# Pairwise embedding-field dot products feeding a three-layer network for 512 samples

A Trainium2 kernel in raw Bass, and a series of changes to it. Each change is traced through the code, then its result is given.

The gpsimd queue gathers embedding rows of the 27 largest tables, while the other 23 fields are picked by PE matmuls of one-hot vectors with tables split into `hi` and `lo`; the vector engine masks the picks and PE folds them into sums that the scalar engine places in `xt`. Sixteen steps of 32 samples follow: PE transposes a gathered block into `tr` where the step needs a new one, the scalar engine lays the step's part out in `xt`, and the scalar and vector engines spread it into a block-diagonal `bd`. PE multiplies `xt` by `bd` into two alternating halves of `gram`, and both engines copy the wanted pairs into `z`. Seven chunks of steps then pass through `top1`, `turn`, `relu_h1`, `top2` and `last`, threaded between later steps by the `middle` and `after` tables. Each engine runs its own program, and counted semaphores order every hand-over and every reuse of a buffer.

## The inputs

The reference program's inputs, by name, type and shape:

~~~text
dense_ctx: float32 [512, 16]
ids: int32 [512, 50]
tbl_0: float32 [1250, 16]
tbl_1: float32 [125000, 16]
tbl_2: float32 [12500, 16]
tbl_3: float32 [12500, 16]
tbl_4: float32 [12500, 16]
tbl_5: float32 [125000, 16]
tbl_6: float32 [125000, 16]
tbl_7: float32 [12500, 16]
tbl_8: float32 [1000, 16]
tbl_9: float32 [1250, 16]
tbl_10: float32 [1250, 16]
tbl_11: float32 [125000, 16]
tbl_12: float32 [1250, 16]
tbl_13: float32 [1000, 16]
tbl_14: float32 [1000, 16]
tbl_15: float32 [12500, 16]
tbl_16: float32 [125000, 16]
tbl_17: float32 [1250, 16]
tbl_18: float32 [12500, 16]
tbl_19: float32 [125000, 16]
tbl_20: float32 [1000, 16]
tbl_21: float32 [125000, 16]
tbl_22: float32 [1250, 16]
tbl_23: float32 [1250, 16]
tbl_24: float32 [125000, 16]
tbl_25: float32 [1250, 16]
tbl_26: float32 [12500, 16]
tbl_27: float32 [125000, 16]
tbl_28: float32 [125000, 16]
tbl_29: float32 [1250, 16]
tbl_30: float32 [125000, 16]
tbl_31: float32 [12500, 16]
tbl_32: float32 [125000, 16]
tbl_33: float32 [125000, 16]
tbl_34: float32 [1250, 16]
tbl_35: float32 [125000, 16]
tbl_36: float32 [1000, 16]
tbl_37: float32 [1000, 16]
tbl_38: float32 [12500, 16]
tbl_39: float32 [12500, 16]
tbl_40: float32 [12500, 16]
tbl_41: float32 [12500, 16]
tbl_42: float32 [1000, 16]
tbl_43: float32 [1250, 16]
tbl_44: float32 [1000, 16]
tbl_45: float32 [1250, 16]
tbl_46: float32 [1000, 16]
tbl_47: float32 [1250, 16]
tbl_48: float32 [1000, 16]
tbl_49: float32 [12500, 16]
W_top1: float32 [1241, 512]
b_top1: float32 [512]
W_top2: float32 [512, 256]
b_top2: float32 [256]
W_top3: float32 [256, 1]
~~~

## The kernel

This version passes the check below.

~~~python
import numpy as np
import concourse.bass as bass
from concourse import mybir
from contextlib import ExitStack
P = 128
FIELDS, DIM, BATCH = 50, 16, 512
GROUPS = P // DIM
LOWER = 5
LOCALS = BATCH // GROUPS
STEP = 4
STEPS = LOCALS // STEP
PER_STEP = STEP * GROUPS
GATHERED = 27
PICKED = FIELDS - GATHERED
LOW = 8
SHORT, LONG = 1000, 1250
SHORTS = 10
LONGS = PICKED - SHORTS
TABS = PICKED + LONGS
QUAD = 32
PER = 6
BATCHES = [range(g, min(g + PER, PICKED)) for g in range(0, PICKED, PER)]
LAST_ROWS = STEP * GATHERED
BLOCKS = -(-(STEPS - 1) * LAST_ROWS // P) + 1
BLOCK_OF = [-(-(k + 1) * LAST_ROWS // P) - 1 for k in range(STEPS - 1)] + [BLOCKS - 1]
AHEAD = 11
H1, H2 = 512, 256
MS = H1 // P
K1 = 13
SETS = {"A": (0, 13), "B": (13, 26), "C": (26, 39), "D": (39, 50)}
LEFT = list(range(0, 50)) + list(range(0, 13))
RIGHT = list(range(13, 50)) + list(range(26, 50))
RCOL = 64
BANDS = {"A": (0, LEFT[0:39]), "D": (39, LEFT[39:63]),
         "B": (RCOL, RIGHT[0:37]), "C": (RCOL + 37, RIGHT[37:61])}
NL, NR = len(LEFT), len(RIGHT)
COLS = 13
WL, WR = 24, 26
SPARE = 125
CHUNKS = [range(0, 4), range(4, 8), range(8, 11), range(11, 13), range(13, 14), range(14, 15), range(15, 16)]
TAB_PARTS = [slice(0, 9), slice(9, PICKED), slice(PICKED, TABS)]
def field_order(sizes):
    order = sorted(range(len(sizes)), key=lambda f: (-sizes[f], f))
    return order[:GATHERED] + sorted(order[GATHERED:], key=lambda f: (sizes[f], f))
def w1_rows(order):
    pair, n = {}, 0
    for i in range(FIELDS):
        for j in range(i + 1, FIELDS):
            pair[(i, j)] = n
            n += 1
    rows = np.full((P, K1), -1, np.int64)
    for name, (lo, hi) in SETS.items():
        first, members = BANDS[name]
        for c in range(hi - lo):
            for r, m in enumerate(members):
                a, b = order[m], order[lo + c]
                key = (min(a, b), max(a, b))
                if key in pair:
                    rows[first + r, c] = pair.pop(key)
    assert not pair
    for k in range(DIM + 1):
        rows[SPARE + k % 3, k // 3] = n + k
    return rows
C_ID, C_FOLD, C_MASK, C_Q, C_QB, C_H, C_ALL = 0, 128, 192, 200, 202, 204, 205
def constants():
    c = np.zeros((P, C_ALL), np.float32)
    p = np.arange(P)
    c[:, C_ID:C_ID + P] = np.eye(P)
    for odd in range(2):
        c[p, C_FOLD + QUAD * odd + DIM * odd + p % DIM] = 1
    c[p, C_MASK + p // DIM] = 1
    c[:, C_Q], c[:, C_Q + 1] = p, -p
    c[:, C_QB], c[:, C_QB + 1] = P + p % QUAD, -(P + p % QUAD)
    c[:, C_H] = p // DIM
    return c
def build(nc, table, idx, offs, picked_ids, tabs_in, const_in, rest_in, zrow_in, corner_in, w1_in, w2_in, b2_in,
          w3_in, scratch, out):
    fp32, f32r = mybir.dt.float32, mybir.dt.float32r
    i32, u8 = mybir.dt.int32, mybir.dt.uint8
    ALU, ACT, AX = mybir.AluOpType, mybir.ActivationFunctionType, mybir.AxisListType
    with ExitStack() as ctx:
        def sb(name, shape, dt=fp32):
            return ctx.enter_context(nc.sbuf_tensor(name, shape, dt))
        def ps(name, shape):
            return ctx.enter_context(nc.psum_tensor(name, shape, fp32))
        def sem(name):
            return ctx.enter_context(nc.semaphore(name))
        ids = sb("ids", [P, BLOCKS * GROUPS], i32)
        off = sb("off", [P, BLOCKS * GROUPS], i32)
        rows = sb("rows", [P, BLOCKS * GROUPS], i32)
        emb = sb("emb", [P, BLOCKS, GROUPS * DIM])
        const = sb("const", [P, C_ALL])
        NF = PICKED * BATCH // P
        pid = sb("pid", [P, NF], i32)
        qh32 = sb("qh32", [P, 2, NF], i32)
        qh8 = sb("qh8", [P, 2, NF], u8)
        QB = -(-LONGS // 4)
        qb = sb("qb", [P, QB, BATCH], u8)
        w1 = sb("w1", [P, K1, H1])
        qh = w1[:, :, :].rearrange("p k n -> p (k n)").bitcast(u8)[:, 0:2 * PICKED * BATCH]
        qh = qh.rearrange("p (a f b) -> p a f b", a=2, b=BATCH)
        hi = sb("hi", [P, TABS, P], f32r)
        lo = sb("lo", [P, TABS, P], f32r)
        NOH, NMK = 4, 2 * PER
        onehot = sb("onehot", [P, NOH, BATCH], f32r)
        onehot_b = sb("onehot_b", [P, 2, BATCH], f32r)
        apart = sb("apart", [P, 2, BATCH])
        masked = sb("masked", [P, NMK, BATCH])
        flat = sb("flat", [P, (BLOCKS - 1) * P])
        xt = sb("xt", [P, STEPS, STEP, P])
        NBD = 2
        bd = sb("bd", [P, NBD, GROUPS, STEP, FIELDS])
        z = sb("z", [P, K1, BATCH])
        w2 = sb("w2", [P, MS, H2])
        b2 = sb("b2", [P, H2])
        w3 = sb("w3", [P, H2])
        h1 = sb("h1", [P, H1])
        h1s = sb("h1s", [P, MS, 64])
        h1t = sb("h1t", [P, MS, P])
        h2 = sb("h2", [P, H2])
        h2w = sb("h2w", [P, H2])
        y = sb("y", [P, len(CHUNKS)])
        tabs = z[:, :, :].rearrange("p k b -> p (k b)")[:, 0:TABS * P].rearrange("p (g x) -> p g x", x=P)
        tr = ps("tr", [P, P])
        gram = ps("gram", [P, 2, STEP, 256])
        h1p = ps("h1p", [P, H1])
        h1tp = ps("h1tp", [P, MS, P])
        h2p = ps("h2p", [P, 512])
        pick = gram[:, :, :, :].rearrange("p a b n -> p (a b n)").rearrange("p (s n) -> p s n", n=BATCH)
        sums = [h1p[:, :], h1tp[:, :, :].rearrange("p m b -> p (m b)"), h2p[:, :], h1p[:, :]]
        ids_here, rows_ready = sem("ids_here"), sem("rows_ready")
        const_here, pid_here = sem("const_here"), sem("pid_here")
        tabs_here = [sem(f"tabs_here{i}") for i in range(3)]
        split, qh_ready, scratch_ready = sem("split"), sem("qh_ready"), sem("scratch_ready")
        qh_here = [sem(f"qh_here{i}") for i in range(len(BATCHES))]
        qb_here = sem("qb_here")
        hi_ready, lo_ready = sem("hi_ready"), sem("lo_ready")
        even_ready, odd_ready, onehot_b_ready = sem("even_ready"), sem("odd_ready"), sem("onehot_b_ready")
        apart_ready = sem("apart_ready")
        picked, masked_ready = sem("picked"), sem("masked_ready")
        summed, small_ready = sem("summed"), sem("small_ready")
        rest_here, w1_here, w2_here = sem("rest_here"), sem("w1_here"), sem("w2_here")
        gathered = [sem(f"gathered{j}") for j in range(BLOCKS)]
        turned, flat_ready, xt_ready = sem("turned"), sem("flat_ready"), sem("xt_ready")
        bd_low, bd_high, h1_added = sem("bd_low"), sem("bd_high"), sem("h1_added")
        gram_ready, z_d, z_c, z_a, z_b = [sem(n) for n in ("gram_ready", "z_d", "z_c", "z_a", "z_b")]
        h1_ready, h1_copied, h1_turned, h1t_ready = sem("h1_ready"), sem("h1_copied"), sem("h1_turned"), sem("h1t_ready")
        h2_ready, h2_biased, y_ready, stored = sem("h2_ready"), sem("h2_biased"), sem("y_ready"), sem("stored")
        block = ctx.enter_context(nc.Block())
        def samples(c):
            return len(CHUNKS[c]) * PER_STEP
        def gram_at(first, n, k, width, at, cols):
            v = gram[first:first + n, k % 2, :, 0:GROUPS * width]
            return v.rearrange("p b (o j) -> p b o j", j=width)[:, :, :, at:at + cols]
        def z_at(first, n, k, cols):
            v = z[first:first + n, 0:cols, k * PER_STEP:(k + 1) * PER_STEP]
            return v.rearrange("p c (b o) -> p b o c", o=GROUPS)
        @block.gpsimd
        def _(pool):
            pool.wait_ge(rows_ready, 1)
            for k in range(BLOCKS):
                for o in range(GROUPS):
                    n = k * GROUPS + o
                    pool.indirect_dma_start(
                        out=emb[:, k, o * DIM:(o + 1) * DIM], out_offset=None, in_=table[:, :],
                        in_offset=bass.IndirectOffsetOnAxis(ap=rows[:, n:n + 1], axis=0)).then_inc(gathered[k], 16)
        @block.sync
        def _(sp):
            sp.dma_start(ids[:, :], idx).then_inc(ids_here, 16)
            sp.dma_start(off[:, :], offs).then_inc(ids_here, 16)
            sp.wait_ge(qh_ready, 1)
            sp.dma_start(scratch.rearrange("a (p x) -> p a x", p=P), qh8[:, :, :]).then_inc(scratch_ready, 16)
            sp.wait_ge(scratch_ready, 16)
            fields = scratch.rearrange("a (f b) -> a f b", b=BATCH)
            for i, f in enumerate(BATCHES):
                f = slice(f[0], f[-1] + 1)
                sp.dma_start(qh[:, :, f, :], fields[:, f, :].partition_broadcast(P)).then_inc(qh_here[i], 16)
                if i < 2:
                    sp.dma_start(tabs[:, TAB_PARTS[i + 1], :], tabs_in[:, TAB_PARTS[i + 1], :]).then_inc(tabs_here[i + 1], 16)
                if i == 0:
                    for j in range(P // QUAD):
                        own = fields[0, SHORTS + j:PICKED:4, :]
                        sp.dma_start(qb[QUAD * j:QUAD * (j + 1), 0:own.shape[0], :],
                                     own.partition_broadcast(QUAD)).then_inc(qb_here, 16)
            sp.wait_ge(lo_ready, 3)
            sp.dma_start(z[SPARE:P, :, :], rest_in).then_inc(rest_here, 16)
            sp.dma_start(z[NL:NL + 1, :, :], zrow_in).then_inc(rest_here, 16)
            sp.dma_start(z[39:NL, 11:13, :], corner_in).then_inc(rest_here, 16)
            sp.dma_start(w2[:, :, :], w2_in).then_inc(w2_here, 16)
            sp.dma_start(b2[:, :], b2_in.partition_broadcast(P)).then_inc(w2_here, 16)
            sp.dma_start(w3[:, :], w3_in.partition_broadcast(P)).then_inc(w2_here, 16)
            sp.wait_ge(masked_ready, PICKED)
            for part in (slice(0, 4), slice(4, 8), slice(8, K1)):
                sp.dma_start(w1[:, part, :], w1_in[:, part, :]).then_inc(w1_here, 16)
            for c, steps in enumerate(CHUNKS):
                sp.wait_ge(y_ready, c + 1)
                at = steps[0] * PER_STEP
                sp.dma_start(out[at:at + samples(c), :], y[0:samples(c), c:c + 1]).then_inc(stored, 16)
            sp.wait_ge(stored, 16 * len(CHUNKS))
        @block.tensor
        def _(pe):
            def pick_rows(g):
                pe.wait_ge(odd_ready if g % 2 else even_ready, g // 2 + 1)
                pe.wait_ge(lo_ready, 1 if g < 9 else 2 if g < SHORTS else 3)
                if g >= 4:
                    pe.wait_ge(masked_ready, g - 3)
                terms = [(hi, g, onehot[:, g % NOH, :]), (lo, g, onehot[:, g % NOH, :])]
                if g >= SHORTS:
                    b = g - SHORTS
                    pe.wait_ge(onehot_b_ready, b // 4 + 1)
                    terms += [(hi, PICKED + b, onehot_b[:, b // 4 % 2, :]), (lo, PICKED + b, onehot_b[:, b // 4 % 2, :])]
                for i, (part, at, moving) in enumerate(terms):
                    mm = nc.tensor.matmul(pick[:, g % 4, :], part[:, at, :], moving,
                                          start=i == 0, stop=i == len(terms) - 1)
                mm.then_inc(picked, 1)
            def add_up(t):
                n = len(BATCHES[t])
                pe.wait_ge(masked_ready, BATCHES[t][-1] + 1)
                if t == 3:
                    pe.wait_ge(small_ready, 1)
                first = t % 2 * PER
                for odd in range(2):
                    for j in range(GROUPS // 2):
                        o = 2 * j + odd
                        mm = nc.tensor.matmul(
                            sums[t][QUAD * j:QUAD * (j + 1), 0:n * LOCALS],
                            const[:, C_FOLD + QUAD * odd:C_FOLD + QUAD * (odd + 1)],
                            masked[:, first:first + n, o * LOCALS:(o + 1) * LOCALS], start=odd == 0, stop=odd == 1)
                mm.then_inc(summed, 1)
            def top1(c, blocks):
                n = samples(c)
                at = CHUNKS[c][0] * PER_STEP
                if blocks[0] == 0:
                    pe.wait_ge(z_a, CHUNKS[c][-1] + 1)
                    pe.wait_ge(z_b, CHUNKS[c][-1] + 1)
                    if c:
                        pe.wait_ge(h1_copied, c)
                    else:
                        pe.wait_ge(w1_here, 48)
                        pe.wait_ge(rest_here, 48)
                ways = P // n
                for k in blocks:
                    w = k % ways
                    mm = nc.tensor.matmul(h1p[n * w:n * (w + 1), :], z[:, k, at:at + n], w1[:, k, :],
                                          start=k < ways, stop=k + ways >= K1)
                if blocks[-1] == K1 - 1:
                    mm.then_inc(h1_ready, 1)
            def turn(c):
                pe.wait_ge(h1_copied, c + 1)
                if c:
                    pe.wait_ge(h1t_ready, c)
                for m in range(MS):
                    mm = nc.tensor.transpose(h1tp[:, m, :], h1[:, m * P:(m + 1) * P], const[:, C_ID:C_ID + P])
                mm.then_inc(h1_turned, 1)
            def top2(c):
                n = samples(c)
                if c == 0:
                    pe.wait_ge(w2_here, 48)
                else:
                    pe.wait_ge(h2_biased, c)
                pe.wait_ge(h1t_ready, c + 1)
                for m in range(MS):
                    mm = nc.tensor.matmul(h2p[0:n, 0:H2], h1t[:, m, 0:n], w2[:, m, :], start=m == 0, stop=m == MS - 1)
                mm.then_inc(h2_ready, 1)
            def turn_step(k):
                j = BLOCK_OF[k]
                if k and j == BLOCK_OF[k - 1]:
                    return
                pe.wait_ge(gathered[j], 16 * GROUPS)
                if j:
                    pe.wait_ge(flat_ready, j)
                nc.tensor.transpose(tr[:, :], emb[:, j, :], const[:, C_ID:C_ID + P]).then_inc(turned, 1)
            def multiply(k):
                pe.wait_ge(bd_low, k + 1)
                pe.wait_ge(bd_high, k + 1)
                if k >= 2:
                    pe.wait_ge(z_a, k - 1)
                    pe.wait_ge(z_b, k - 1)
                for b in range(STEP):
                    nc.tensor.matmul(gram[0:NL, k % 2, b, 0:GROUPS * WL], xt[:, k, b, 0:NL],
                                     bd[:, k % NBD, :, b, FIELDS - WL:FIELDS], start=True, stop=True)
                    mm = nc.tensor.matmul(gram[RCOL:RCOL + NR, k % 2, b, 0:GROUPS * WR], xt[:, k, b, RCOL:RCOL + NR],
                                          bd[:, k % NBD, :, b, 0:WR], start=True, stop=True)
                mm.then_inc(gram_ready, 1)
            pe.wait_ge(const_here, 16)
            for g in range(PICKED):
                pick_rows(g)
                if g % PER == 1 and g > PER:
                    add_up(g // PER - 1)
            add_up(len(BATCHES) - 1)
            middle = {7: [(turn, 0)], 11: [(turn, 1)], 13: [(turn, 2), (top1, 3, range(K1))],
                      14: [(top1, 4, range(K1))], 15: [(top1, 5, range(K1))]}
            after = {4: [(top1, 0, range(0, 5))], 5: [(top1, 0, range(5, 9))], 6: [(top1, 0, range(9, K1))],
                     7: [(top2, 0)],
                     8: [(top1, 1, range(0, 5))], 9: [(top1, 1, range(5, 9))], 10: [(top1, 1, range(9, K1))],
                     11: [(top2, 1), (top1, 2, range(0, 5))], 12: [(top1, 2, range(5, K1))],
                     13: [(top2, 2), (turn, 3), (top2, 3)], 14: [(turn, 4), (top2, 4)],
                     15: [(turn, 5), (top1, 6, range(K1)), (top2, 5), (turn, 6), (top2, 6)]}
            turn_step(0)
            for k in range(STEPS):
                if k > AHEAD:
                    turn_step(k)
                elif k < AHEAD:
                    turn_step(k + 1)
                for stage, *what in middle.get(k, []):
                    stage(*what)
                multiply(k)
                for stage, *what in after.get(k, []):
                    stage(*what)
        @block.scalar
        def _(act):
            act.dma_start(pid[:, :], picked_ids).then_inc(pid_here, 16)
            act.dma_start(const[:, :], const_in).then_inc(const_here, 16)
            act.dma_start(tabs[:, TAB_PARTS[0], :], tabs_in[:, TAB_PARTS[0], :]).then_inc(tabs_here[0], 16)
            def tables(i):
                act.wait_ge(tabs_here[i], 16)
                nc.scalar.copy(hi[:, TAB_PARTS[i], :], tabs[:, TAB_PARTS[i], :]).then_inc(hi_ready, 1)
            made = []
            def one_hot(dst, q, minus, ready):
                n, i = dst.shape[0], len(made)
                if i >= 2:
                    act.wait_ge(*made[i - 2])
                nc.scalar.activation(apart[0:n, i % 2, :], q, ACT.Abs, bias=const[0:n, minus:minus + 1]).then_inc(apart_ready, 1)
                act.wait_ge(apart_ready, i + 1)
                nc.scalar.activation(dst, apart[0:n, i % 2, :], ACT.Relu, bias=1.0, scale=-1.0).then_inc(ready, 1)
                made.append((ready, 1 + sum(m[0] is ready for m in made)))
            def place_sums(t):
                act.wait_ge(summed, t + 1)
                n, at = len(BATCHES[t]), BATCHES[t][0]
                src = sums[t][:, 0:n * LOCALS].rearrange("p (f b) -> p b f", b=LOCALS)
                for to in (GATHERED, RCOL + GATHERED - 13, RCOL + 37 + GATHERED - 26):
                    dst = xt[:, :, :, to + at:to + at + n].rearrange("p k b f -> p (k b) f")
                    cp = nc.scalar.copy(dst, src)
                cp.then_inc(small_ready, 1)
            tables(0)
            act.wait_ge(const_here, 16)
            for g in range(0, PICKED, 2):
                if g % PER == 0:
                    act.wait_ge(qh_here[g // PER], 16)
                if g in (2, 4):
                    tables(g // 2)
                if g >= SHORTS and (g - SHORTS) % 4 == 0:
                    b = (g - SHORTS) // 4
                    if b == 0:
                        act.wait_ge(qb_here, 64)
                    if b >= 2:
                        act.wait_ge(picked, SHORTS + 4 * (b - 1))
                    n = QUAD * min(4, LONGS - 4 * b)
                    one_hot(onehot_b[0:n, b % 2, :], qb[0:n, b, :], C_QB + 1, onehot_b_ready)
                if g >= NOH:
                    act.wait_ge(picked, g - NOH + 1)
                one_hot(onehot[:, g % NOH, :], qh[:, 0, g, :], C_Q + 1, even_ready)
                if g % PER == 4 and g > PER:
                    place_sums(g // PER - 1)
            for t in range(len(BATCHES)):
                if PER * (t + 1) + 4 >= PICKED:
                    place_sums(t)
            def lay_out(k):
                j = BLOCK_OF[k]
                new = k == 0 or j > BLOCK_OF[k - 1]
                if new:
                    act.wait_ge(turned, j + 1)
                if j < BLOCKS - 1:
                    if new:
                        nc.scalar.copy(flat[:, j * P:(j + 1) * P], tr[:, :]).then_inc(flat_ready, 1)
                    act.wait_ge(flat_ready, j + 1)
                    src = flat[:, k * LAST_ROWS:(k + 1) * LAST_ROWS]
                else:
                    src = tr[:, 0:LAST_ROWS]
                src = src.rearrange("p (b f) -> p b f", f=GATHERED)
                for at, n, to in ((0, GATHERED, 0), (0, 13, 50), (13, GATHERED - 13, RCOL), (26, GATHERED - 26, RCOL + 37)):
                    cp = nc.scalar.copy(xt[:, k, :, to:to + n], src[:, :, at:at + n])
                cp.then_inc(xt_ready, 1)
                if k >= NBD:
                    act.wait_ge(gram_ready, k - NBD + 1)
                act.wait_ge(xt_ready, k + 1)
                for o in range(LOWER, GROUPS):
                    cp = nc.scalar.mul(bd[:, k % NBD, o, :, :], xt[:, k, :, COLS:COLS + FIELDS],
                                       const[:, C_MASK + o:C_MASK + o + 1])
                cp.then_inc(bd_high, 1)
            def copy_h1(c):
                act.wait_ge(h1_ready, c + 1)
                if c:
                    act.wait_ge(h1_turned, c)
                nc.scalar.copy(h1[:, :], h1p[:, :]).then_inc(h1_copied, 1)
            middle = {13: 3, 14: 4, 15: 5}
            after = {6: 0, 10: 1, 12: 2, 15: 6}
            lay_out(0)
            for k in range(STEPS):
                if k > AHEAD:
                    lay_out(k)
                elif k < AHEAD:
                    lay_out(k + 1)
                if k in middle:
                    copy_h1(middle[k])
                act.wait_ge(gram_ready, k + 1)
                nc.scalar.copy(z_at(96, RCOL + NR - 96, k, COLS),
                               gram_at(96, RCOL + NR - 96, k, WR, COLS, COLS)).then_inc(z_c, 1)
                act.wait_ge(z_d, k + 1)
                nc.scalar.copy(z_at(0, 39, k, COLS), gram_at(0, 39, k, WL, 11, COLS)).then_inc(z_a, 1)
                if k in after:
                    copy_h1(after[k])
        @block.vector
        def _(dve):
            dve.wait_ge(ids_here, 32)
            nc.vector.tensor_tensor(rows[:, :], ids[:, :], off[:, :], ALU.add).then_inc(rows_ready, 1)
            dve.wait_ge(pid_here, 16)
            nc.vector.tensor_scalar(qh32[:, 0, :], pid[:, :], 3, None, ALU.logical_shift_right).then_inc(split, 1)
            nc.vector.tensor_scalar(qh32[:, 1, :], pid[:, :], LOW - 1, None, ALU.bitwise_and).then_inc(split, 1)
            dve.wait_ge(split, 2)
            nc.vector.tensor_copy(qh8[:, :, :], qh32[:, :, :]).then_inc(qh_ready, 1)
            def rest_of_tables(i):
                dve.wait_ge(hi_ready, i + 1)
                nc.vector.tensor_tensor(lo[:, TAB_PARTS[i], :], tabs[:, TAB_PARTS[i], :],
                                        hi[:, TAB_PARTS[i], :].bitcast(fp32), ALU.subtract).then_inc(lo_ready, 1)
            rest_of_tables(0)
            dve.wait_ge(const_here, 16)
            def mask(g):
                dve.wait_ge(picked, g + 1)
                if g >= NMK:
                    dve.wait_ge(summed, g // PER - 1)
                nc.vector.scalar_tensor_tensor(out=masked[:, g % NMK, :], in0=qh[:, 1, g, :],
                                               scalar=const[:, C_H:C_H + 1], in1=pick[:, g % 4, :],
                                               op0=ALU.is_equal, op1=ALU.mult).then_inc(masked_ready, 1)
            for g in range(PICKED):
                if g % PER == 0:
                    dve.wait_ge(qh_here[g // PER], 16)
                if g % 2:
                    if g >= NOH:
                        dve.wait_ge(picked, g - NOH + 1)
                    nc.vector.tensor_scalar(onehot[:, g % NOH, :], qh[:, 0, g, :], const[:, C_Q:C_Q + 1], None,
                                            ALU.is_equal).then_inc(odd_ready, 1)
                if g >= 2:
                    mask(g - 2)
                if g in (3, 5):
                    rest_of_tables(g // 2)
            mask(PICKED - 2)
            mask(PICKED - 1)
            dve.wait_ge(small_ready, len(BATCHES))
            def spread(k):
                dve.wait_ge(xt_ready, k + 1)
                if k >= NBD:
                    dve.wait_ge(gram_ready, k - NBD + 1)
                shape = [P, LOWER, STEP, FIELDS]
                cols = xt[:, k, :, COLS:COLS + FIELDS].unsqueeze(1).to_broadcast(shape)
                own = const[:, C_MASK:C_MASK + LOWER].unsqueeze(2).unsqueeze(3).to_broadcast(shape)
                nc.vector.tensor_tensor(bd[:, k % NBD, 0:LOWER], cols, own, ALU.mult).then_inc(bd_low, 1)
            added = [0]
            def relu_h1(c):
                n = samples(c)
                dve.wait_ge(h1_turned, c + 1)
                if c:
                    dve.wait_ge(h2_ready, c)
                src = h1tp[:, :, 0:n]
                if n <= P // 2:
                    parts = h1tp[:, :, :].rearrange("p m (w n) -> p m n w", n=n)
                    src = h1s[:, :, 0:n]
                    nc.vector.tensor_reduce(src, parts, AX.X, ALU.add).then_inc(h1_added, 1)
                    added[0] += 1
                    dve.wait_ge(h1_added, added[0])
                nc.vector.tensor_scalar(h1t[:, :, 0:n], src, 0.0, None, ALU.max).then_inc(h1t_ready, 1)
            def last(c):
                n = samples(c)
                dve.wait_ge(h2_ready, c + 1)
                if c == 0:
                    dve.wait_ge(w2_here, 48)
                else:
                    dve.wait_ge(y_ready, c)
                nc.vector.tensor_tensor(h2[0:n, :], h2p[0:n, 0:H2], b2[0:n, :], ALU.add).then_inc(h2_biased, 1)
                dve.wait_ge(h2_biased, c + 1)
                nc.vector.scalar_tensor_tensor(out=h2w[0:n, :], in0=h2[0:n, :], scalar=0.0, in1=w3[0:n, :],
                                               op0=ALU.max, op1=ALU.mult, accum_out=y[0:n, c:c + 1]).then_inc(y_ready, 1)
            middle = {7: [(relu_h1, 0)], 8: [(last, 0)], 11: [(relu_h1, 1)], 12: [(last, 1)], 13: [(relu_h1, 2)],
                      14: [(last, 3)], 15: [(last, 4)]}
            after = {13: [(relu_h1, 3), (last, 2)], 14: [(relu_h1, 4)], 15: [(relu_h1, 5), (last, 5), (relu_h1, 6), (last, 6)]}
            spread(0)
            for k in range(STEPS):
                if k > AHEAD:
                    spread(k)
                elif k < AHEAD:
                    spread(k + 1)
                for stage, c in middle.get(k, []):
                    stage(c)
                dve.wait_ge(gram_ready, k + 1)
                nc.vector.tensor_copy(z_at(QUAD, NL - QUAD, k, 11), gram_at(QUAD, NL - QUAD, k, WL, 0, 11)).then_inc(z_d, 1)
                dve.wait_ge(z_c, k + 1)
                nc.vector.tensor_copy(z_at(RCOL, 37, k, COLS), gram_at(RCOL, 37, k, WR, 0, COLS)).then_inc(z_b, 1)
                for stage, c in after.get(k, []):
                    stage(c)
def kernel(**inputs):
    import concourse.bacc as bacc
    from concourse.bass_utils import run_bass_kernel_spmd as run
    nc = bacc.Bacc("TRN2", target_bir_lowering=False, num_devices=1)
    tables = [np.asarray(inputs[f"tbl_{f}"]) for f in range(FIELDS)]
    sizes = [t.shape[0] for t in tables]
    order = field_order(sizes)
    assert [sizes[f] for f in order[GATHERED:]] == [SHORT] * SHORTS + [LONG] * LONGS
    ids = np.asarray(inputs["ids"])
    mine = ids.reshape(LOCALS, GROUPS, FIELDS)[..., order[:GATHERED]].transpose(0, 2, 1).reshape(-1, GROUPS)
    starts = np.cumsum([0] + [sizes[f] for f in order[:GATHERED - 1]]).astype(np.int32)
    begin = np.tile(starts, LOCALS)
    idx = np.zeros((BLOCKS * P, GROUPS), np.int32)
    offs = np.zeros((BLOCKS * P, GROUPS), np.int32)
    for at, rows in ((0, slice(0, -LAST_ROWS)), ((BLOCKS - 1) * P, slice(-LAST_ROWS, None))):
        n = len(begin[rows])
        idx[at:at + n] = mine[rows]
        offs[at:at + n] = begin[rows, None]
    idx, offs = (np.ascontiguousarray(a.reshape(BLOCKS, P, GROUPS).transpose(1, 0, 2)).reshape(P, -1) for a in (idx, offs))
    picked_ids = np.ascontiguousarray(
        ids.reshape(LOCALS, GROUPS, FIELDS)[..., order[GATHERED:]].transpose(2, 1, 0)).reshape(P, -1)
    tabs = np.zeros((P, TABS, LOW * DIM), np.float32)
    for g, f in enumerate(order[GATHERED:]):
        wide = np.zeros((2 * P * LOW, DIM), np.float32)
        wide[:sizes[f]] = tables[f]
        wide = wide.reshape(2, P, LOW * DIM)
        tabs[:, g] = wide[0]
        if g >= SHORTS:
            b = g - SHORTS
            tabs[QUAD * (b % 4):QUAD * (b % 4 + 1), PICKED + b] = wide[1, :QUAD]
    dense = np.asarray(inputs["dense_ctx"])
    rest = np.zeros((3, K1, BATCH), np.float32)
    for k in range(DIM):
        rest[k % 3, k // 3] = dense[:, k]
    rest[DIM % 3, DIM // 3] = 1.0
    w = np.concatenate([np.asarray(inputs["W_top1"]), np.asarray(inputs["b_top1"])[None], np.zeros((1, H1), np.float32)])
    arrays = {
        "table": np.concatenate([tables[f] for f in order[:GATHERED]], axis=0),
        "idx": idx,
        "offs": offs,
        "picked_ids": picked_ids,
        "tabs": tabs,
        "const": constants(),
        "rest": rest,
        "zrow": np.zeros((1, K1, BATCH), np.float32),
        "corner": np.zeros((NL - 39, 2, BATCH), np.float32),
        "w1": np.ascontiguousarray(w[w1_rows(order)]),
        "w2": np.ascontiguousarray(np.asarray(inputs["W_top2"]).reshape(MS, P, H2).transpose(1, 0, 2)),
        "b2": np.asarray(inputs["b_top2"]),
        "w3": np.ascontiguousarray(np.asarray(inputs["W_top3"]).reshape(-1)),
    }
    aps = [nc.dram_tensor("in_" + n, a.shape, mybir.dt.from_np(a.dtype), kind="ExternalInput").ap()
           for n, a in arrays.items()]
    scratch = nc.dram_tensor("scratch", (2, PICKED * BATCH), mybir.dt.uint8, kind="Internal").ap()
    out = nc.dram_tensor("out", (BATCH, 1), mybir.dt.float32, kind="ExternalOutput").ap()
    build(nc, *aps, scratch, out)
    r = run(nc, [{"in_" + n: a for n, a in arrays.items()}], core_ids=[0])
    return r.results[0]["out"]
~~~

## The check

Each version is built for the chip and then run in the instruction-level simulator with its race detector on. The run must end, and the outputs must be finite and agree with the reference within bounds. A version can fail by a data race (a PSUM bank conflict among them), a semaphore race, a deadlock, NaN or inf, wrong values, a read of memory that it has not written, or a refusal by the build. The simulator fills memory that was never written with NaN and refuses most reads of bytes that still belong to an earlier tile.

## Change 1, to the kernel above

~~~diff
--- before.py
+++ after.py
@@ -10,7 +10,7 @@
 STEP = 4
 STEPS = LOCALS // STEP
 PER_STEP = STEP * GROUPS
-GATHERED = 27
+GATHERED = 29
 PICKED = FIELDS - GATHERED
 LOW = 8
 SHORT, LONG = 1000, 1250
@@ -18,6 +18,8 @@
 LONGS = PICKED - SHORTS
 TABS = PICKED + LONGS
 QUAD = 32
+ON_ACT = [g for g in range(PICKED) if g % 3 == 2]
+ON_DVE = [g for g in range(PICKED) if g not in ON_ACT]
 PER = 6
 BATCHES = [range(g, min(g + PER, PICKED)) for g in range(0, PICKED, PER)]
 LAST_ROWS = STEP * GATHERED
@@ -135,7 +137,7 @@
         qh_here = [sem(f"qh_here{i}") for i in range(len(BATCHES))]
         qb_here = sem("qb_here")
         hi_ready, lo_ready = sem("hi_ready"), sem("lo_ready")
-        even_ready, odd_ready, onehot_b_ready = sem("even_ready"), sem("odd_ready"), sem("onehot_b_ready")
+        onehot_act, onehot_dve, onehot_b_ready = sem("onehot_act"), sem("onehot_dve"), sem("onehot_b_ready")
         apart_ready = sem("apart_ready")
         picked, masked_ready = sem("picked"), sem("masked_ready")
         summed, small_ready = sem("summed"), sem("small_ready")
@@ -200,7 +202,10 @@
         @block.tensor
         def _(pe):
             def pick_rows(g):
-                pe.wait_ge(odd_ready if g % 2 else even_ready, g // 2 + 1)
+                if g in ON_ACT:
+                    pe.wait_ge(onehot_act, ON_ACT.index(g) + 1)
+                else:
+                    pe.wait_ge(onehot_dve, ON_DVE.index(g) + 1)
                 pe.wait_ge(lo_ready, 1 if g < 9 else 2 if g < SHORTS else 3)
                 if g >= 4:
                     pe.wait_ge(masked_ready, g - 3)
@@ -315,15 +320,18 @@
             def tables(i):
                 act.wait_ge(tabs_here[i], 16)
                 nc.scalar.copy(hi[:, TAB_PARTS[i], :], tabs[:, TAB_PARTS[i], :]).then_inc(hi_ready, 1)
-            made = []
-            def one_hot(dst, q, minus, ready):
-                n, i = dst.shape[0], len(made)
+            def one_hot(g):
+                i = ON_ACT.index(g)
+                act.wait_ge(qh_here[g // PER], 16)
                 if i >= 2:
-                    act.wait_ge(*made[i - 2])
-                nc.scalar.activation(apart[0:n, i % 2, :], q, ACT.Abs, bias=const[0:n, minus:minus + 1]).then_inc(apart_ready, 1)
+                    act.wait_ge(onehot_act, i - 1)
+                nc.scalar.activation(apart[:, i % 2, :], qh[:, 0, g, :], ACT.Abs,
+                                     bias=const[:, C_Q + 1:C_Q + 2]).then_inc(apart_ready, 1)
+                if g >= NOH:
+                    act.wait_ge(picked, g - NOH + 1)
                 act.wait_ge(apart_ready, i + 1)
-                nc.scalar.activation(dst, apart[0:n, i % 2, :], ACT.Relu, bias=1.0, scale=-1.0).then_inc(ready, 1)
-                made.append((ready, 1 + sum(m[0] is ready for m in made)))
+                nc.scalar.activation(onehot[:, g % NOH, :], apart[:, i % 2, :], ACT.Relu,
+                                     bias=1.0, scale=-1.0).then_inc(onehot_act, 1)
             def place_sums(t):
                 act.wait_ge(summed, t + 1)
                 n, at = len(BATCHES[t]), BATCHES[t][0]
@@ -333,23 +341,12 @@
                     cp = nc.scalar.copy(dst, src)
                 cp.then_inc(small_ready, 1)
             tables(0)
+            tables(1)
+            tables(2)
             act.wait_ge(const_here, 16)
-            for g in range(0, PICKED, 2):
-                if g % PER == 0:
-                    act.wait_ge(qh_here[g // PER], 16)
-                if g in (2, 4):
-                    tables(g // 2)
-                if g >= SHORTS and (g - SHORTS) % 4 == 0:
-                    b = (g - SHORTS) // 4
-                    if b == 0:
-                        act.wait_ge(qb_here, 64)
-                    if b >= 2:
-                        act.wait_ge(picked, SHORTS + 4 * (b - 1))
-                    n = QUAD * min(4, LONGS - 4 * b)
-                    one_hot(onehot_b[0:n, b % 2, :], qb[0:n, b, :], C_QB + 1, onehot_b_ready)
-                if g >= NOH:
-                    act.wait_ge(picked, g - NOH + 1)
-                one_hot(onehot[:, g % NOH, :], qh[:, 0, g, :], C_Q + 1, even_ready)
+            for g in range(PICKED):
+                if g in ON_ACT:
+                    one_hot(g)
                 if g % PER == 4 and g > PER:
                     place_sums(g // PER - 1)
             for t in range(len(BATCHES)):
@@ -429,7 +426,7 @@
                     if g >= NOH:
                         dve.wait_ge(picked, g - NOH + 1)
                     nc.vector.tensor_scalar(onehot[:, g % NOH, :], qh[:, 0, g, :], const[:, C_Q:C_Q + 1], None,
-                                            ALU.is_equal).then_inc(odd_ready, 1)
+                                            ALU.is_equal).then_inc(onehot_dve, 1)
                 if g >= 2:
                     mask(g - 2)
                 if g in (3, 5):
~~~

The change raises GATHERED to 29, splits the one-hots into ON_ACT and ON_DVE with new semaphores, and takes the onehot_b work out of the scalar engine's loop. Two things are to be checked: whether every onehot_b_ready value that pick_rows waits for is signalled by some engine, and whether the fields the vector loop builds under `if g % 2` are those that onehot_dve counts for ON_DVE.

`pick_rows` runs for g = 0 to 20, and from g = 10 on `pe.wait_ge(onehot_b_ready, b // 4 + 1)` asks for counts 1, 2 and 3. The increments came from `one_hot(onehot_b[0:n, b % 2, :], qb[0:n, b, :], C_QB + 1, onehot_b_ready)`, which the diff deletes, and the new `one_hot(g)` raises only `apart_ready` and `onehot_act`. For want of these increments PE could not pass g = 10, but it comes to g = 0 first.

ON_ACT is 2, 5, 8 and so on to 20, and ON_DVE begins 0, 1, 3, 4. The vector loop still tests `if g % 2:`, so its first one-hot is field 1, written to slot 1, and that raises `onehot_dve` to 1.

`pick_rows(0)` waits for `ON_DVE.index(g) + 1`, which is 1, so field 1's signal releases it. Its matmuls read `onehot[:, g % NOH, :]`, slot 0. Odd fields fill slots 1 and 3, and the first write to slot 0 is the scalar engine's field 8, held until `picked` is 5. The first pick reads memory that has not been written.

Verdict: it reads memory that it has not written, or goes out of bounds.

Result: the version read memory that it had not written, or went out of bounds.

~~~text
RuntimeError: Attempt to read data for sbuf tensor onehot (id: 18) accessed memory that's uninitialized
~~~

## Change 2, to the kernel above

~~~diff
--- before.py
+++ after.py
@@ -121,7 +121,7 @@
         h2w = sb("h2w", [P, H2])
         y = sb("y", [P, len(CHUNKS)])
         tabs = z[:, :, :].rearrange("p k b -> p (k b)")[:, 0:TABS * P].rearrange("p (g x) -> p g x", x=P)
-        tr = ps("tr", [P, P])
+        tr = ps("tr", [P, 2, 256])
         gram = ps("gram", [P, 2, STEP, 256])
         h1p = ps("h1p", [P, H1])
         h1tp = ps("h1tp", [P, MS, P])
@@ -267,9 +267,9 @@
                 if k and j == BLOCK_OF[k - 1]:
                     return
                 pe.wait_ge(gathered[j], 16 * GROUPS)
-                if j:
-                    pe.wait_ge(flat_ready, j)
-                nc.tensor.transpose(tr[:, :], emb[:, j, :], const[:, C_ID:C_ID + P]).then_inc(turned, 1)
+                if j >= 2:
+                    pe.wait_ge(flat_ready, j - 1)
+                nc.tensor.transpose(tr[:, j % 2, 0:P], emb[:, j, :], const[:, C_ID:C_ID + P]).then_inc(turned, 1)
             def multiply(k):
                 pe.wait_ge(bd_low, k + 1)
                 pe.wait_ge(bd_high, k + 1)
@@ -362,11 +362,11 @@
                     act.wait_ge(turned, j + 1)
                 if j < BLOCKS - 1:
                     if new:
-                        nc.scalar.copy(flat[:, j * P:(j + 1) * P], tr[:, :]).then_inc(flat_ready, 1)
+                        nc.scalar.copy(flat[:, j * P:(j + 1) * P], tr[:, j % 2, 0:P]).then_inc(flat_ready, 1)
                     act.wait_ge(flat_ready, j + 1)
                     src = flat[:, k * LAST_ROWS:(k + 1) * LAST_ROWS]
                 else:
-                    src = tr[:, 0:LAST_ROWS]
+                    src = tr[:, j % 2, 0:LAST_ROWS]
                 src = src.rearrange("p (b f) -> p b f", f=GATHERED)
                 for at, n, to in ((0, GATHERED, 0), (0, 13, 50), (13, GATHERED - 13, RCOL), (26, GATHERED - 26, RCOL + 37)):
                     cp = nc.scalar.copy(xt[:, k, :, to:to + n], src[:, :, at:at + n])
@@ -471,8 +471,8 @@
                 nc.vector.scalar_tensor_tensor(out=h2w[0:n, :], in0=h2[0:n, :], scalar=0.0, in1=w3[0:n, :],
                                                op0=ALU.max, op1=ALU.mult, accum_out=y[0:n, c:c + 1]).then_inc(y_ready, 1)
             middle = {7: [(relu_h1, 0)], 8: [(last, 0)], 11: [(relu_h1, 1)], 12: [(last, 1)], 13: [(relu_h1, 2)],
-                      14: [(last, 3)], 15: [(last, 4)]}
-            after = {13: [(relu_h1, 3), (last, 2)], 14: [(relu_h1, 4)], 15: [(relu_h1, 5), (last, 5), (relu_h1, 6), (last, 6)]}
+                      14: [(last, 2), (last, 3)], 15: [(last, 4)]}
+            after = {13: [(relu_h1, 3)], 14: [(relu_h1, 4)], 15: [(relu_h1, 5), (last, 5), (relu_h1, 6), (last, 6)]}
             spread(0)
             for k in range(STEPS):
                 if k > AHEAD:
~~~

The change gives tr two halves used by alternate blocks, loosens the flat_ready wait in turn_step, and moves last(2) on the vector engine from the end of step 13 into step 14. Two things are to be checked: whether each half of tr is copied out before turn_step rewrites it, and whether last(2) can run, after spread(14), without needing anything PE issues behind top2(3).

`tr` is now 2 x 256 fp32, 2048 bytes per partition. Block j uses half `j % 2`, and for j >= 2 `pe.wait_ge(flat_ready, j - 1)` means that blocks 0 to j - 2 are copied, so each half's bytes are out before they are rewritten. Both halves, however, fill one bank on all 128 partitions.

`turn_step(0)` raises `turned` to 1, and step 0 issues `turn_step(1)` with no `flat_ready` wait. `lay_out(0)` waits only for `turned` 1 before it copies half 0, so nothing orders that read against the second transpose. The Trainium skill's page "PSUM — Partial Sum Buffer" states that a TensorE write and a ScalarE read on one bank and quadrant collide even at disjoint columns. This is a data race.

`last(2)` now follows `spread(14)`, which waits for `xt_ready` 15. `lay_out(14)` needs `turned` 13, from `turn_step(14)`, which PE issues behind `top2(3)`; that waits for `h2_biased` 3, which `last(2)` gives. This circle is a second fault, but it closes at step 13, long after step 0.

Verdict: it fails with a data race.

Result: the version failed with a data race.

~~~text
PsumBankConflict: PSUM bank conflict (core 0): Activation READ(tr) and the earlier PE WRITE(tr) both use PSUM bank 0, partitions 0-31, and nothing orders them: the earlier instruction is PE instruction #106 and engine Activation is only synchronized with PE instructions through #105. Two engines may not access one 2048-byte PSUM bank within the same 32-partition quadrant at the same time, reads included and whether or not their bytes overlap (here partitions 0-127 on PE and 0-127 on Activation): the bank is one single-ported RAM per partition and the hardware does not arbitrate. On trn2 the NEFF runs to completion and NRT reports TRAINIUM_NC_ERROR_TYPE_PSUM_COLLISION (NRT_EXEC_COMPLETED_WITH_ERR, code 1004), a colliding read can return corrupted data and a colliding Activation or DVE write is mostly dropped; measured for every pairing of a PE write, an Activation read or write and a DVE read or write in one block, clean across quadrants and across banks. Order the two with a semaphore wait, or put them on different banks. (neuron-cc's scheduler fences such pairs, in a pass concourse does not run; Tile serializes the accesses to each PSUM bank.)
[cut]
~~~

## Change 3, to the kernel above

~~~diff
--- before.py
+++ after.py
@@ -10,7 +10,7 @@
 STEP = 4
 STEPS = LOCALS // STEP
 PER_STEP = STEP * GROUPS
-GATHERED = 27
+GATHERED = 29
 PICKED = FIELDS - GATHERED
 LOW = 8
 SHORT, LONG = 1000, 1250
@@ -18,6 +18,8 @@
 LONGS = PICKED - SHORTS
 TABS = PICKED + LONGS
 QUAD = 32
+ON_ACT = [g for g in range(PICKED) if g % 3 == 2]
+ON_DVE = [g for g in range(PICKED) if g not in ON_ACT]
 PER = 6
 BATCHES = [range(g, min(g + PER, PICKED)) for g in range(0, PICKED, PER)]
 LAST_ROWS = STEP * GATHERED
@@ -135,7 +137,7 @@
         qh_here = [sem(f"qh_here{i}") for i in range(len(BATCHES))]
         qb_here = sem("qb_here")
         hi_ready, lo_ready = sem("hi_ready"), sem("lo_ready")
-        even_ready, odd_ready, onehot_b_ready = sem("even_ready"), sem("odd_ready"), sem("onehot_b_ready")
+        onehot_act, onehot_dve, onehot_b_ready = sem("onehot_act"), sem("onehot_dve"), sem("onehot_b_ready")
         apart_ready = sem("apart_ready")
         picked, masked_ready = sem("picked"), sem("masked_ready")
         summed, small_ready = sem("summed"), sem("small_ready")
@@ -200,7 +202,10 @@
         @block.tensor
         def _(pe):
             def pick_rows(g):
-                pe.wait_ge(odd_ready if g % 2 else even_ready, g // 2 + 1)
+                if g in ON_ACT:
+                    pe.wait_ge(onehot_act, ON_ACT.index(g) + 1)
+                else:
+                    pe.wait_ge(onehot_dve, ON_DVE.index(g) + 1)
                 pe.wait_ge(lo_ready, 1 if g < 9 else 2 if g < SHORTS else 3)
                 if g >= 4:
                     pe.wait_ge(masked_ready, g - 3)
@@ -315,15 +320,18 @@
             def tables(i):
                 act.wait_ge(tabs_here[i], 16)
                 nc.scalar.copy(hi[:, TAB_PARTS[i], :], tabs[:, TAB_PARTS[i], :]).then_inc(hi_ready, 1)
-            made = []
-            def one_hot(dst, q, minus, ready):
-                n, i = dst.shape[0], len(made)
+            def one_hot(g):
+                i = ON_ACT.index(g)
+                act.wait_ge(qh_here[g // PER], 16)
                 if i >= 2:
-                    act.wait_ge(*made[i - 2])
-                nc.scalar.activation(apart[0:n, i % 2, :], q, ACT.Abs, bias=const[0:n, minus:minus + 1]).then_inc(apart_ready, 1)
+                    act.wait_ge(onehot_act, i - 1)
+                nc.scalar.activation(apart[:, i % 2, :], qh[:, 0, g, :], ACT.Abs,
+                                     bias=const[:, C_Q + 1:C_Q + 2]).then_inc(apart_ready, 1)
+                if g >= NOH:
+                    act.wait_ge(picked, g - NOH + 1)
                 act.wait_ge(apart_ready, i + 1)
-                nc.scalar.activation(dst, apart[0:n, i % 2, :], ACT.Relu, bias=1.0, scale=-1.0).then_inc(ready, 1)
-                made.append((ready, 1 + sum(m[0] is ready for m in made)))
+                nc.scalar.activation(onehot[:, g % NOH, :], apart[:, i % 2, :], ACT.Relu,
+                                     bias=1.0, scale=-1.0).then_inc(onehot_act, 1)
             def place_sums(t):
                 act.wait_ge(summed, t + 1)
                 n, at = len(BATCHES[t]), BATCHES[t][0]
@@ -333,23 +341,12 @@
                     cp = nc.scalar.copy(dst, src)
                 cp.then_inc(small_ready, 1)
             tables(0)
+            tables(1)
+            tables(2)
             act.wait_ge(const_here, 16)
-            for g in range(0, PICKED, 2):
-                if g % PER == 0:
-                    act.wait_ge(qh_here[g // PER], 16)
-                if g in (2, 4):
-                    tables(g // 2)
-                if g >= SHORTS and (g - SHORTS) % 4 == 0:
-                    b = (g - SHORTS) // 4
-                    if b == 0:
-                        act.wait_ge(qb_here, 64)
-                    if b >= 2:
-                        act.wait_ge(picked, SHORTS + 4 * (b - 1))
-                    n = QUAD * min(4, LONGS - 4 * b)
-                    one_hot(onehot_b[0:n, b % 2, :], qb[0:n, b, :], C_QB + 1, onehot_b_ready)
-                if g >= NOH:
-                    act.wait_ge(picked, g - NOH + 1)
-                one_hot(onehot[:, g % NOH, :], qh[:, 0, g, :], C_Q + 1, even_ready)
+            for g in range(PICKED):
+                if g in ON_ACT:
+                    one_hot(g)
                 if g % PER == 4 and g > PER:
                     place_sums(g // PER - 1)
             for t in range(len(BATCHES)):
@@ -425,11 +422,20 @@
             for g in range(PICKED):
                 if g % PER == 0:
                     dve.wait_ge(qh_here[g // PER], 16)
-                if g % 2:
+                if g >= SHORTS and (g - SHORTS) % 4 == 0:
+                    b = (g - SHORTS) // 4
+                    if b == 0:
+                        dve.wait_ge(qb_here, 64)
+                    if b >= 2:
+                        dve.wait_ge(picked, SHORTS + 4 * (b - 1))
+                    n = QUAD * min(4, LONGS - 4 * b)
+                    nc.vector.tensor_scalar(onehot_b[0:n, b % 2, :], qb[0:n, b, :], const[0:n, C_QB:C_QB + 1], None,
+                                            ALU.is_equal).then_inc(onehot_b_ready, 1)
+                if g in ON_DVE:
                     if g >= NOH:
                         dve.wait_ge(picked, g - NOH + 1)
                     nc.vector.tensor_scalar(onehot[:, g % NOH, :], qh[:, 0, g, :], const[:, C_Q:C_Q + 1], None,
-                                            ALU.is_equal).then_inc(odd_ready, 1)
+                                            ALU.is_equal).then_inc(onehot_dve, 1)
                 if g >= 2:
                     mask(g - 2)
                 if g in (3, 5):
~~~

The change raises GATHERED to 29, shares the one-hots between the engines by ON_ACT and ON_DVE, and builds onehot_b on the vector engine. Two things are to be checked: whether the onehot_act and onehot_dve counts in pick_rows match the order in which each engine produces its fields, and whether each onehot_b slot is rewritten only after the picks that read it, without a circular wait.

ON_ACT is 2, 5, 8, 11, 14, 17, 20 and ON_DVE holds the other fourteen fields. Each engine's loop runs g upward, so the field at index n of its list makes increment n + 1, which is the count `pick_rows` asks for. Both engines wait for `picked` g - 3 before writing `onehot[:, g % NOH, :]`, so pick g - 4 has left the slot. `apart` slot `i % 2` is rewritten after `onehot_act` i - 1, which Relu i - 2 raised.

With 11 long fields the vector engine builds `onehot_b` at g = 10, 14 and 18, into slots 0, 1 and 0. The third build waits for `picked` 14, so picks 10 to 13, the readers of slot 0, are done. It covers 96 partitions; `tabs` is zero in rows 96 to 127 for fields 18 to 20, so the finite values left there add nothing.

Iteration 17 has already run `mask(15)`, which needed `picked` 16, so the wait for 14 holds nothing up. Pick g needs `masked_ready` g - 3, made in vector iteration g - 2, so the waits point to earlier fields and form no circle.

Verdict: it passes the check.

Result: the version passed the check.

## Change 4, to the kernel above

~~~diff
--- before.py
+++ after.py
@@ -23,7 +23,7 @@
 LAST_ROWS = STEP * GATHERED
 BLOCKS = -(-(STEPS - 1) * LAST_ROWS // P) + 1
 BLOCK_OF = [-(-(k + 1) * LAST_ROWS // P) - 1 for k in range(STEPS - 1)] + [BLOCKS - 1]
-AHEAD = 11
+AHEAD = 7
 H1, H2 = 512, 256
 MS = H1 // P
 K1 = 13
@@ -37,7 +37,8 @@
 COLS = 13
 WL, WR = 24, 26
 SPARE = 125
-CHUNKS = [range(0, 4), range(4, 8), range(8, 11), range(11, 13), range(13, 14), range(14, 15), range(15, 16)]
+CHUNKS = [range(0, 4), range(4, 8), range(8, 10), range(10, 12), range(12, 14), range(14, 15), range(15, 16)]
+GROUPED = [[0], [1], [2, 3], [4, 5], [6]]
 TAB_PARTS = [slice(0, 9), slice(9, PICKED), slice(PICKED, TABS)]
 def field_order(sizes):
     order = sorted(range(len(sizes)), key=lambda f: (-sizes[f], f))
~~~

The change lowers AHEAD to 7, redraws CHUNKS so that three chunks hold two steps each, and adds a list GROUPED that nothing reads. Two things are to be checked: whether the fixed middle and after schedules still issue each stage where its waits can be met, and whether top1 and relu_h1 split and sum h1p rightly for the new chunk sizes.

With AHEAD = 7, PE, scalar and vector engines each take index 0, then 1 to 7 during steps 0 to 6, nothing at step 7, and index k at steps 8 to 15: sixteen indices once each. `turn_step(8)` stands behind `top2(0)`, whose `h1t_ready` 1 comes from `relu_h1(0)` in vector step 7, ahead of `spread(8)`. `top1` waits for `z_a` and `z_b` counts 4, 8, 10, 12, 14, 15, 16 and starts in steps 4, 8, 11, 13, 14, 15, 15; each count needs only steps already multiplied.

Chunk sizes are 128, 128, 64, 64, 64, 32, 32, so `ways` is 1, 1, 2, 2, 2, 4, 4 and all 128 rows of `h1p` are written. At 64, even k go to rows 0-63 and odd k to rows 64-127, starting at k = 0 and 1. The Trainium skill's page "PSUM — Partial Sum Buffer" says a starting matmul clears only the quadrants it writes, so neither start disturbs the other sum.

`relu_h1` views 128 columns as `(w n)` and adds over w; `h1s` is 64 wide, enough for n = 64. Its wait for `h2_ready` c protects `h1t`.

Verdict: it passes the check.

Result: the version passed the check.
